# A change to a kernel

A Trainium2 kernel in Tile. Each change is traced through the code before it is run; then its result is given, and at the end why.

## The reference

~~~python
import numpy as np
import jax
import jax.numpy as jnp
def _softmax(x, axis=-1):
    return jax.nn.softmax(x, axis=axis)
def _gelu(x):
    return jax.nn.gelu(x, approximate=True)
def _silu(x):
    return jax.nn.silu(x)
def _sigmoid(x):
    return jax.nn.sigmoid(x)
def _layernorm(x, axis=-1, eps=1e-05):
    m = jnp.mean(x, axis=axis, keepdims=True)
    v = jnp.var(x, axis=axis, keepdims=True)
    return (x - m) / jnp.sqrt(v + eps)
def _scatter_add(tgt, idx, src, axis=0):
    return tgt.at[idx].add(src)
def _segment_sum(src, seg, n):
    return jax.ops.segment_sum(src, seg, n)
kernel_name = 'mk_adaln_d1_jaxref_r8_97f226'
def setup_inputs(seed: int=0):
    np.random.seed(seed)
    _w = jnp.asarray
    def _L0_attn_setup():
        import jax, jax.numpy as jnp
        import numpy as np
        LR = 0.001
        def _mlp(params, h):
            W1, b1, W2, b2 = params
            return jax.nn.silu(h @ W1 + b1) @ W2 + b2
        key = jax.random.key(seed)
        ks = jax.random.split(key, 6)
        B, S, D = (8, 256, 128)
        sc = 1.0 / np.sqrt(D)
        x = jax.random.normal(ks[0], (B, S, D), dtype=jnp.float32)
        W_Q = jax.random.normal(ks[1], (D, D), dtype=jnp.float32) * sc
        W_KV = jax.random.normal(ks[2], (D, 2 * D), dtype=jnp.float32) * sc
        W1 = jax.random.normal(ks[3], (D, D), dtype=jnp.float32) * sc
        b1 = jnp.zeros((D,), dtype=jnp.float32)
        W2 = jax.random.normal(ks[4], (D, D), dtype=jnp.float32) * sc
        b2 = jnp.zeros((D,), dtype=jnp.float32)
        return {'x': x, 'W_Q': W_Q, 'W_KV': W_KV, 'W1': W1, 'b1': b1, 'W2': W2, 'b2': b2}
    _L0_attn_in = _L0_attn_setup()
    def _L0_ffn_setup():
        import jax, jax.numpy as jnp
        import numpy as np
        import math
        D_MODEL, D_FF, N_EXPERTS, TOP_K, N_SHARED = (128, 512, 8, 2, 1)
        B, T = (4, 128)
        SCALE = 1.0 / math.sqrt(N_SHARED + TOP_K / N_EXPERTS)
        key = jax.random.key(seed)
        ks = jax.random.split(key, 10)
        s1 = 1.0 / math.sqrt(D_MODEL)
        s2 = 1.0 / math.sqrt(D_FF)
        return {'x': jax.random.normal(ks[0], (B, T, D_MODEL), dtype=jnp.float32), 'w_router': jax.random.normal(ks[1], (N_EXPERTS, D_MODEL), dtype=jnp.float32) * s1, 'W1': jax.random.normal(ks[2], (N_EXPERTS, D_FF, D_MODEL), dtype=jnp.float32) * s1, 'b1': jax.random.normal(ks[3], (N_EXPERTS, D_FF), dtype=jnp.float32) * 0.02, 'W2': jax.random.normal(ks[4], (N_EXPERTS, D_MODEL, D_FF), dtype=jnp.float32) * s2, 'b2': jax.random.normal(ks[5], (N_EXPERTS, D_MODEL), dtype=jnp.float32) * 0.02, 'Ws1': jax.random.normal(ks[6], (D_FF, D_MODEL), dtype=jnp.float32) * s1, 'bs1': jax.random.normal(ks[7], (D_FF,), dtype=jnp.float32) * 0.02, 'Ws2': jax.random.normal(ks[8], (D_MODEL, D_FF), dtype=jnp.float32) * s2, 'bs2': jax.random.normal(ks[9], (D_MODEL,), dtype=jnp.float32) * 0.02}
    _L0_ffn_in = _L0_ffn_setup()
    _L0_c = _w((lambda *s: np.random.randn(*s).astype(np.float32) * 0.05)(4, 128))
    _L0_wmod = _w((lambda *s: np.random.randn(*s).astype(np.float32) * 0.05)(128, 6 * 128) * 128 ** (-0.5))
    _d = {'L0_attn_x': _L0_attn_in['x'], 'L0_attn_W_Q': _L0_attn_in['W_Q'], 'L0_attn_W_KV': _L0_attn_in['W_KV'], 'L0_attn_W1': _L0_attn_in['W1'], 'L0_attn_b1': _L0_attn_in['b1'], 'L0_attn_W2': _L0_attn_in['W2'], 'L0_attn_b2': _L0_attn_in['b2'], 'L0_ffn_w_router': _L0_ffn_in['w_router'], 'L0_ffn_W1': _L0_ffn_in['W1'], 'L0_ffn_b1': _L0_ffn_in['b1'], 'L0_ffn_W2': _L0_ffn_in['W2'], 'L0_ffn_b2': _L0_ffn_in['b2'], 'L0_ffn_Ws1': _L0_ffn_in['Ws1'], 'L0_ffn_bs1': _L0_ffn_in['bs1'], 'L0_ffn_Ws2': _L0_ffn_in['Ws2'], 'L0_ffn_bs2': _L0_ffn_in['bs2'], 'L0_c': _L0_c, 'L0_wmod': _L0_wmod}
    _x0 = _d['L0_attn_x']
    _d['L0_attn_x'] = jax.random.normal(jax.random.fold_in(jax.random.key(seed), 1), (4, 1024, 128), dtype=_x0.dtype)
    del _x0
    return _d
def reference(L0_attn_x, L0_attn_W_Q, L0_attn_W_KV, L0_attn_W1, L0_attn_b1, L0_attn_W2, L0_attn_b2, L0_ffn_w_router, L0_ffn_W1, L0_ffn_b1, L0_ffn_W2, L0_ffn_b2, L0_ffn_Ws1, L0_ffn_bs1, L0_ffn_Ws2, L0_ffn_bs2, L0_c, L0_wmod):
    def _L0_attn_ref(x, W_Q, W_KV, W1, b1, W2, b2):
        import jax, jax.numpy as jnp
        import numpy as np
        LR = 0.001
        def _mlp(params, h):
            W1, b1, W2, b2 = params
            return jax.nn.silu(h @ W1 + b1) @ W2 + b2
        kv = x @ W_KV
        k, v = jnp.split(kv, 2, axis=-1)
        k = jnp.swapaxes(k, 0, 1)
        v = jnp.swapaxes(v, 0, 1)
        def loss_fn(params, k_t, v_t):
            return jnp.mean((_mlp(params, k_t) - v_t) ** 2)
        def step(params, kvt):
            k_t, v_t = kvt
            g = jax.grad(loss_fn)(params, k_t, v_t)
            new_params = tuple((p - LR * gp for p, gp in zip(params, g)))
            return (new_params, None)
        params, _ = jax.lax.scan(step, (W1, b1, W2, b2), (k, v))
        q = x @ W_Q
        return _mlp(params, q)
    def _L0_ffn_ref(x, w_router, W1, b1, W2, b2, Ws1, bs1, Ws2, bs2):
        import jax, jax.numpy as jnp
        import numpy as np
        import math
        D_MODEL, D_FF, N_EXPERTS, TOP_K, N_SHARED = (128, 512, 8, 2, 1)
        B, T = (4, 128)
        SCALE = 1.0 / math.sqrt(N_SHARED + TOP_K / N_EXPERTS)
        logits = jnp.einsum('btd,ed->bte', x, w_router)
        probs = jax.nn.softmax(logits, axis=-1)
        vals, idx = jax.lax.top_k(probs, TOP_K)
        gates = jnp.sum(jax.nn.one_hot(idx, N_EXPERTS, dtype=x.dtype) * vals[..., None], axis=-2)
        hs = jax.nn.gelu(jnp.einsum('btd,fd->btf', x, Ws1) + bs1)
        acc = jnp.einsum('btf,df->btd', hs, Ws2) + bs2
        h = jax.nn.gelu(jnp.einsum('btd,efd->btef', x, W1) + b1)
        y = jnp.einsum('btef,edf->bted', h, W2) + b2
        acc = acc + jnp.einsum('bted,bte->btd', y, gates)
        return SCALE * acc
    x = L0_attn_x
    mod = (_silu(L0_c) @ L0_wmod).reshape(L0_c.shape[0], 6, 1, -1)
    sa, ca, ga, sb, cb, gb = (mod[:, 0], mod[:, 1], mod[:, 2], mod[:, 3], mod[:, 4], mod[:, 5])
    ga = (2 * (ga >= 0) - 1) * jnp.maximum(jnp.abs(ga), 0.25)
    gb = (2 * (gb >= 0) - 1) * jnp.maximum(jnp.abs(gb), 0.25)
    h = _layernorm(x, axis=-1) * (1 + ca) + sa
    x = x + ga * _L0_attn_ref(h, L0_attn_W_Q, L0_attn_W_KV, L0_attn_W1, L0_attn_b1, L0_attn_W2, L0_attn_b2)
    h = _layernorm(x, axis=-1) * (1 + cb) + sb
    x = x + gb * _L0_ffn_ref(h, L0_ffn_w_router, L0_ffn_W1, L0_ffn_b1, L0_ffn_W2, L0_ffn_b2, L0_ffn_Ws1, L0_ffn_bs1, L0_ffn_Ws2, L0_ffn_bs2)
    return x
_drawn_inputs = setup_inputs
def setup_inputs(seed=0):
    import zlib
    import numpy as np
    out = dict(_drawn_inputs(seed))
    spreads = {'L0_attn_b1': (0.0, 0.558), 'L0_attn_b2': (0.0, 0.332)}
    factors = {'L0_attn_W_KV': 8.0,
     'L0_ffn_b1': 42.401,
     'L0_ffn_b2': 28.111,
     'L0_ffn_bs1': 8.0,
     'L0_ffn_bs2': 8.0}
    for name, (base, spread) in spreads.items():
        noise = np.random.default_rng([zlib.crc32(name.encode()), seed]).standard_normal(out[name].shape)
        drawn = base * np.exp(spread * noise) if base else spread * noise
        out[name] = jnp.asarray(drawn.astype(out[name].dtype))
    for name, factor in factors.items():
        out[name] = (out[name] * factor).astype(out[name].dtype)
    return out
~~~

## The kernel

This version passes the check below. Parts that the changes do not touch are left out, as marked.

~~~python
import math
from contextlib import ExitStack
import concourse.bass as bass
import concourse.tile as tile
from concourse import mybir
from concourse.bass import ts
from concourse.masks import make_identity
from concourse._compat import with_exitstack
F32 = mybir.dt.float32
AF = mybir.ActivationFunctionType
ALU = mybir.AluOpType
AX = mybir.AxisListType
PSUM = bass.MemoryType.PSUM
DRAM = bass.MemoryType.DRAM
P = 128
# ... lines 16 to 20 left out
def kernel_body(
# ... lines 22 to 26 left out
    w1: bass.AP,
    b1: bass.AP,
    w2: bass.AP,
    w2t: bass.AP,
    b2: bass.AP,
# ... lines 32 to 43 left out
):
    nc = tc.nc
    B, S, D = x.shape
    NE = e_b2.shape[0]
    NFC = e_w1t.shape[2] // P
    NX = NE + 1
    NCH = S // P
    NT = B * NCH
    BLK = 4
    NBLK = NT // BLK
    BT = BLK * P
    NTOK = NT * P
# ... lines 56 to 66 stand in the diff
    wpool = ctx.enter_context(tc.tile_pool(name="wpool", bufs=1))
    big = ctx.enter_context(tc.tile_pool(name="big", bufs=1))
    hpool = ctx.enter_context(tc.tile_pool(name="hpool", bufs=1))
    ct_sb = const.tile([P, B], F32, name="ct_sb")
    nc.sync.dma_start(ct_sb, c_t)
    wmod_sb = const.tile([P, 6, D], F32, name="wmod_sb")
# ... lines 73 to 76 left out
    def tok(ap, j):
        b, i = j // half, j % half
        return ap[b, i * BT:(i + 1) * BT, :].rearrange("(c p) d -> p c d", p=P)
    for j in order:
        nc.sync.dma_start(x_sb[:, ts(j, BLK), :], tok(x, j))
    wq_sb = const.tile([P, D], F32, name="wq_sb")
# ... lines 83 to 100 stand in the diff
    sw2 = const.tile([P, NFC, D], F32, name="sw2")
    eb1 = const.tile([P, NX, NFC], F32, name="eb1")
    eb2 = const.tile([P, D], F32, name="eb2")
    nc.vector.memset(eb2, 0.0)
    nc.gpsimd.dma_start(sw1, s_w1t)
    nc.gpsimd.dma_start(sw2, s_w2t)
# ... lines 107 to 110 left out
    ident = const.tile([P, P], F32, name="ident")
    make_identity(nc, ident)
    ones = const.tile([P, P], F32, name="ones")
    nc.vector.memset(ones, 1.0)
    halves = const.tile([P, 2], F32, name="halves")
    nc.vector.memset(halves[:, 0:1], 1.0)
    nc.vector.memset(halves[:, 1:2], 0.5)
    before = const.tile([P, WIN + ADV, B], F32, name="before")
    nc.gpsimd.memset(before, -ALPHA)
    nc.gpsimd.affine_select(
        out=before, in_=before, compare_op=ALU.is_gt, fill=0.0, base=0,
# ... lines 122 to 127 stand in the diff
    for e in range(NE):
        nc.vector.memset(desc[:, :, e:e + 1], float(NE - e))
    mod = const.tile([P, 6, B], F32, name="mod")
    gb_rep = const.tile([P, B, D], F32, name="gb_rep")
    sc_rep = const.tile([P, B, D], F32, name="sc_rep")
    sh_rep = const.tile([P, B, D], F32, name="sh_rep")
    with tc.tile_pool(name="mtmp", bufs=2) as mt, tc.tile_pool(
        name="mps", bufs=1, space=PSUM
    ) as mps:
        sc = mt.tile([P, B], F32, name="sc")
        nc.scalar.activation(sc, ct_sb, AF.Silu)
# ... lines 139 to 141 left out
        nc.vector.tensor_copy(mod, pm)
        for m in (1, 4):
            nc.vector.tensor_scalar_add(mod[:, m, :], mod[:, m, :], 1.0)
        for m in (2, 5):
            g = mod[:, m, :]
            sgn = mt.tile([P, B], F32, name="sgn")
            nc.vector.tensor_scalar(sgn, g, 0.0, 2.0, ALU.is_ge, ALU.mult)
            mag = mt.tile([P, B], F32, name="mag")
            nc.vector.tensor_scalar(mag, g, -1.0, None, ALU.mult)
            nc.vector.tensor_tensor(mag, mag, g, ALU.max)
            nc.vector.tensor_scalar(mag, mag, 0.25, SCALE if m == 5 else 1.0, ALU.max, ALU.mult)
            nc.vector.scalar_tensor_tensor(g, sgn, -1.0, mag, ALU.add, ALU.mult)
        for m, dst in ((5, gb_rep), (4, sc_rep), (3, sh_rep)):
            pg = mps.tile([P, B, D], F32, name="pg", bufs=2)
            for b in range(B):
                dg = mt.tile([P, P], F32, name="dg")
                nc.vector.tensor_scalar(dg, ident, mod[:, m, b:b + 1], None, ALU.mult)
                nc.tensor.matmul(pg[:, b, :], lhsT=ones, rhs=dg, start=True, stop=True)
            nc.vector.tensor_copy(dst, pg)
    mv = const.tile([P, NT, 2], F32, name="mv")
    rstd = const.tile([P, NT], F32, name="rstd")
# ... lines 163 to 167 left out
    def ln_rstd(j0, j1):
        r = rstd[:, j0 * BLK:j1 * BLK]
        nc.scalar.activation(r, mv[:, j0 * BLK:j1 * BLK, 1], AF.Sqrt, bias=eps_sb)
        nc.vector.reciprocal(r, r)
    def ln_apply(pool, psum, j, shift, scale, dst):
        b = j // half
        pt = psum.tile([P, BT], F32, name="pt", bufs=2)
        for i in range(BLK):
            c = j * BLK + i
            xh = pool.tile([P, D], F32, name="xh", bufs=4)
            nc.vector.tensor_scalar(
                xh, x_sb[:, c, :], mv[:, c, 0:1], rstd[:, c:c + 1], ALU.subtract, ALU.mult
            )
            nc.tensor.transpose(pt[:, ts(i, P)], xh, ident)
        nc.scalar.activation(
            dst, pt, AF.Identity, bias=mod[:, shift, b:b + 1], scale=mod[:, scale, b:b + 1]
        )
    hT = hpool.tile([P, NBLK, BT], F32, name="hT")
    with tc.tile_pool(name="scanbig", bufs=1) as sbig, tc.tile_pool(
        name="kdram", bufs=1, space=DRAM
    ) as kdp:
        kT = sbig.tile([P, S, B], F32, name="kT")
        vT = sbig.tile([P, S, B], F32, name="vT")
# ... lines 191 to 196 stand in the diff
            name="a_ps", bufs=2, space=PSUM
        ) as aps:
            for j in order:
                ln_stats(ap_, j)
                ln_rstd(j, j + 1)
            for j in order:
                b, s0 = j // half, (j % half) * BT
                ln_apply(ap_, aps, j, 0, 1, hT[:, j, :])
                for n in range(3):
                    pk = aps.tile([P, BT], F32, name="pk", bufs=3)
                    w = wq_sb if n == 2 else wkv_sb[:, ts(n, D)]
                    nc.tensor.matmul(pk, lhsT=w, rhs=hT[:, j, :], start=True, stop=True)
                    if n == 0:
                        nc.vector.tensor_copy(kT[:, s0:s0 + BT, b], pk)
                    elif n == 1:
                        nc.scalar.copy(vT[:, s0:s0 + BT, b], pk)
                    else:
                        nc.scalar.copy(qT[:, j, :], pk)
                pr = aps.tile([P, BLK, D], F32, name="pr", bufs=2)
                for i in range(BLK):
                    nc.tensor.matmul(
                        pr[:, i, :], lhsT=hT[:, j, ts(i, P)], rhs=wkv_sb[:, 0:D],
                        start=True, stop=True,
                    )
# ... lines 221 to 241 stand in the diff
            name="s_ps", bufs=1, space=PSUM
        ) as sps, tc.manual_schedule():
# ... lines 244 to 295 stand in the diff
                nc.gpsimd.tensor_tensor(ch[:, :, 0:n], cur, old, ALU.subtract)
                nc.gpsimd.tensor_tensor(
                    sq[:, 0, :, 0:n], ch[:, :, 0:n], ch[:, :, 0:n], ALU.mult
                )
                nc.gpsimd.tensor_tensor(sq[:, 1, :, 0:n], cur, cur, ALU.mult)
                for k in range(2):
# ... lines 302 to 435 stand in the diff
        ) as fps:
            worst = fp.tile([P, 4], F32, name="worst")
            nc.vector.tensor_reduce(
                worst, sums.rearrange("p k v q -> p (k v) q"), AX.X, ALU.max
            )
            pf = fps.tile([1, 4, P], F32, name="pf")
            for k in range(4):
                nc.tensor.transpose(pf[:, k, :], worst[:, k:k + 1], ident)
            top = fp.tile([1, 4], F32, name="top")
            nc.vector.tensor_reduce(top, pf, AX.X, ALU.max)
            ok = fp.tile([1, 2], F32, name="ok")
            nc.vector.scalar_tensor_tensor(
                ok, top[:, 2:4], TOL * TOL / NG, top[:, 0:2], ALU.mult, ALU.is_ge
            )
            nc.vector.tensor_tensor(ok[:, 0:1], ok[:, 0:1], ok[:, 1:2], ALU.mult)
# ... lines 451 to 457 stand in the diff
                with tc.For_i(0, S, 1) as t:
                    kt = op_.tile([P, B], F32, name="kt")
                    nc.vector.tensor_copy(kt, kT[:, bass.ds(t, 1), :].rearrange("p s b -> p (s b)"))
# ... lines 461 to 467 stand in the diff
                    nc.scalar.activation(t1, pz, AF.Tanh, bias=u[:, D + 1:D + 2], scale=0.5)
                    m1 = op_.tile([P, B], F32, name="m1")
                    nc.vector.scalar_tensor_tensor(m1, a1, 1.0, t1, ALU.subtract, ALU.mult)
# ... lines 471 to 480 stand in the diff
                        nc.tensor.transpose(pt1[:, k, :], src, ident)
                    r1 = op_.tile([B, 4, D + 1], F32, name="r1")
# ... lines 483 to 489 stand in the diff
                    nc.tensor.matmul(pu1[:, 0:D], lhsT=r1[:, 0, 0:D], rhs=z1, start=True, stop=True)
                    nc.tensor.matmul(
                        pu1[:, D:D + 2], lhsT=z1, rhs=halves[0:B, :], start=True, stop=True
                    )
                    pv1 = ops.tile([P, 2 * D + 1], F32, name="pv1")
                    nc.tensor.matmul(
                        pv1[:, 0:D], lhsT=r1[:, 1, 0:D], rhs=r1[:, 3, 0:D], start=True, stop=True
                    )
                    nc.tensor.matmul(
# ... lines 499 to 520 stand in the diff
                    nc.tensor.transpose(pyt[:, i, :], yg[:, ts(i, P)], ident)
                xs = x_sb[:, ts(j, BLK), :]
                nc.vector.tensor_tensor(xs, pyt, xs, ALU.add)
                ln_stats(bp, j)
    ln_rstd(0, NBLK)
# ... lines 526 to 538 left out
    with tc.tile_pool(name="r_sb", bufs=1) as rp, tc.tile_pool(
        name="r_ps", bufs=2, space=PSUM
    ) as rps:
        pl = rps.tile([P, NT, NE], F32, name="pl", bufs=1)
        for j in range(NBLK):
            b = j // half
            pt = rps.tile([P, BT], F32, name="pt")
            xh = rp.tile([P, BLK, D], F32, name="xh", bufs=2)
            for i in range(BLK):
                c = j * BLK + i
                nc.vector.tensor_scalar(
                    xh[:, i, :], x_sb[:, c, :], mv[:, c, 0:1], rstd[:, c:c + 1],
                    ALU.subtract, ALU.mult,
                )
                nc.tensor.transpose(pt[:, ts(i, P)], xh[:, i, :], ident)
            nc.scalar.activation(
                hT[:, j, :], pt, AF.Identity, bias=mod[:, 3, b:b + 1], scale=mod[:, 4, b:b + 1]
            )
            hr = rp.tile([P, BLK, D], F32, name="hr", bufs=2)
            nc.gpsimd.tensor_tensor(
                hr, xh, sc_rep[:, b:b + 1, :].to_broadcast([P, BLK, D]), ALU.mult
            )
            nc.gpsimd.tensor_tensor(
                hr, hr, sh_rep[:, b:b + 1, :].to_broadcast([P, BLK, D]), ALU.add
# ... lines 563 to 580 left out
        nc.vector.tensor_tensor(pr, pl, wide(mx), ALU.subtract)
        nc.scalar.activation(pr, pr, AF.Exp)
        sm = row("sm")
        nc.vector.tensor_reduce(sm, pr, AX.X, ALU.add)
        nc.vector.reciprocal(sm, sm)
        nc.vector.tensor_tensor(pr, pr, wide(sm), ALU.mult)
        left = pr
        for k in range(TOP_K):
            top = gate[:, k, :]
            nc.vector.tensor_reduce(top, left, AX.X, ALU.max)
            nc.vector.tensor_tensor(hit[k], left, wide(top), ALU.is_equal)
            nc.vector.tensor_tensor(hit[k], hit[k], desc.to_broadcast([P, NT, NE]), ALU.mult)
            nc.vector.tensor_reduce(mx, hit[k], AX.X, ALU.max)
            nc.vector.tensor_tensor(hit[k], hit[k], wide(mx), ALU.is_equal)
            if k + 1 < TOP_K:
                left = full("left")
                nc.vector.scalar_tensor_tensor(left, hit[k], -4.0, pr, ALU.mult, ALU.add)
        taken = full("taken")
        nc.vector.tensor_tensor(taken, hit[0], hit[1], ALU.add)
        nc.vector.tensor_tensor(gpad[:, :, 0:NE], pr, taken, ALU.mult)
    with tc.tile_pool(name="i_sb", bufs=1) as ip, tc.tile_pool(
        name="e_sb", bufs=2
    ) as ep, tc.tile_pool(name="e_ph", bufs=3, space=PSUM) as eph, tc.tile_pool(
        name="e_py", bufs=2, space=PSUM
    ) as epy, tc.tile_pool(name="e_pt", bufs=2, space=PSUM) as ept, tc.tile_pool(
        name="e_pi", bufs=1, space=PSUM
    ) as epi, tc.manual_schedule():
        def small(name, shape, dtype=F32):
            return ip.tile([P, *shape], dtype, name=name)
        ramp = small("ramp", [P], I32)
        nc.gpsimd.iota(ramp, pattern=[[1, P]], base=0, channel_multiplier=0)
# ... lines 612 to 614 left out
        nc.gpsimd.iota(
            row_i, pattern=[[1, TOP_K], [TOP_K * P, NT]], base=1, channel_multiplier=TOP_K
# ... lines 617 to 620 left out
        nc.gpsimd.iota(edge_i, pattern=[[P, NT]], base=0, channel_multiplier=0)
# ... lines 622 to 625 left out
        nc.gpsimd.affine_select(
            out=tri, in_=tri, compare_op=ALU.is_gt, fill=0.0, base=0, pattern=[[1, P]],
# ... lines 628 to 635 left out
        nc.vector.tensor_tensor(taken, hit[0], hit[1], ALU.add)
        nc.vector.tensor_copy(from_(cum[0], 0), taken)
        at, d = 0, 1
        while d < NT:
            nc.vector.tensor_tensor(
                from_(cum[1 - at], 0), from_(cum[at], 0), from_(cum[at], d), ALU.add
            )
            at, d = 1 - at, 2 * d
        inc = from_(cum[at], 0)
# ... lines 645 to 647 left out
        excl = from_(cum[1 - at], 0)
        nc.vector.tensor_tensor(excl, inc, taken, ALU.subtract)
# ... lines 650 to 660 left out
        nc.vector.tensor_reduce(tiles, over, AX.X, ALU.add)
        h0 = NE // 2
        nc.vector.tensor_copy(ends[0][:, h0:h0 + NE], tiles)
        at, d = 0, 1
        while d < NE:
            nc.vector.tensor_tensor(
                ends[1 - at][:, h0:h0 + NE], ends[at][:, h0:h0 + NE],
                ends[at][:, h0 - d:h0 - d + NE], ALU.add,
            )
            at, d = 1 - at, 2 * d
        end = ends[at][:, h0:h0 + NE]
        first_ = small("first", [NE])
        nc.vector.tensor_tensor(first_, end, tiles, ALU.subtract)
        off = small("off", [NE])
        nc.vector.scalar_tensor_tensor(
            off, first_, float(P), cnt[:, 0, :], ALU.mult, ALU.add
        )
        nc.vector.tensor_tensor(
            excl, excl, off.unsqueeze(1).to_broadcast([P, NT, NE]), ALU.add
        )
        place = small("place", [TOP_K, NT])
        for k in range(TOP_K):
            nc.vector.tensor_tensor(hit[k], hit[k], excl, ALU.mult)
            nc.vector.tensor_reduce(place[:, k, :], hit[k], AX.X, ALU.add)
# ... lines 685 to 691 left out
        nc.vector.scalar_tensor_tensor(loc, til, -float(P), place, ALU.mult, ALU.add)
# ... lines 693 to 698 left out
        nc.vector.tensor_reduce(whose, past, AX.X, ALU.add)
# ... lines 700 to 706 left out
        for k, g in groups:
            c = slice(g * GC, (g + 1) * GC)
# ... lines 709 to 719 left out
            for i, of in enumerate((row1, gate)):
                nc.vector.tensor_tensor(
                    val[:, :, i, :], eq, of[:, k, c].unsqueeze(2).to_broadcast([P, GC, NTL]),
                    ALU.mult,
# ... lines 724 to 733 left out
        def first(j):
            hs = ep.tile([P, NFC, BT], F32, name="hs")
            for f in range(NFC):
                ph = eph.tile([P, BT], F32, name="ph")
                nc.tensor.matmul(
                    ph, lhsT=sw1[:, ts(f, P)], rhs=hT[:, j, :], start=True, stop=True
                )
                nc.scalar.activation(
                    hs[:, f, :], ph, AF.Gelu_apprx_tanh, bias=eb1[:, NE, f:f + 1]
                )
            pgt = ept.tile([P, BT], F32, name="pgt", tag="pt")
            for i in range(BLK):
                nc.tensor.transpose(pgt[:, ts(i, P)], gpad[:, j * BLK + i, :], ident)
            gT = ep.tile([P, BT], F32, name="gT")
            nc.scalar.copy(gT, pgt)
            return hs, gT
        def second(j, hs, gT):
            py = epy.tile([P, BLK, D], F32, name="py")
            for i in range(BLK):
                nc.tensor.matmul(py[:, i, :], lhsT=gT[:, ts(i, P)], rhs=eb2, start=True, stop=False)
                for f in range(NFC):
                    nc.tensor.matmul(
                        py[:, i, :], lhsT=hs[:, f, ts(i, P)], rhs=sw2[:, f, :],
                        start=False, stop=(f == NFC - 1),
                    )
            nc.scalar.copy(acc[:, ts(j, BLK), :], py)
        n = 0
        pending = None
        for j in range(NBLK):
            out_ = first(j)
# ... lines 764 to 775 left out
        nc.vector.tensor_scalar(
            none, inv[:, 0, :], 0.0, float(4 * TOP_K * NTOK), ALU.is_equal, ALU.mult
        )
        rows_i = small("rows_i", [NTL], I32)
        nc.vector.scalar_tensor_tensor(
            rows_i, inv[:, 0, :], -1.0, none, ALU.add, ALU.add
# ... lines 782 to 788 left out
        for e in range(NE):
            dst = b1e if e else b1t
            nc.vector.scalar_tensor_tensor(
                dst, whose.unsqueeze(2).to_broadcast([P, NTL, NFC]), float(e),
                eb1[:, e:e + 1, :].to_broadcast([P, NTL, NFC]), ALU.is_equal, ALU.mult,
            )
            if e:
                nc.vector.tensor_tensor(b1t, b1t, b1e, ALU.add)
# ... lines 797 to 802 left out
        def weights(t):
# ... lines 804 to 806 left out
            w2t = ep.tile([P, NFC, D], F32, name="w2t", bufs=4)
            nc.sync.dma_start(
                w2t, e_w2t[:, bass.ds(e, 1), :, :].rearrange("p e c d -> p (e c) d")
            )
            return w1t, w2t
        def turn(t):
            pt = ept.tile([P, P], F32, name="pt2", tag="pt")
            nc.tensor.transpose(pt, xg_bufs[t % 6], ident)
            xT = ep.tile([P, P], F32, name="xT", bufs=3)
            nc.vector.tensor_copy(xT, pt)
            return xT
        def up(t, xT, w1t):
            ph = eph.tile([P, NFC, P], F32, name="ph2", tag="ph")
            hs = ep.tile([P, NFC, P], F32, name="hs2", bufs=3)
            for f in range(NFC):
                nc.tensor.matmul(
                    ph[:, f, :], lhsT=w1t[:, ts(f, P)], rhs=xT, start=True, stop=True
                )
            for f in range(NFC):
                nc.scalar.activation(
                    hs[:, f, :], ph[:, f, :], AF.Gelu_apprx_tanh, bias=b1t[:, t, f:f + 1]
                )
            return hs
        def down(t, hs, w2t):
            py = epy.tile([P, P], F32, name="py2", tag="py")
            for f in range(NFC):
                nc.tensor.matmul(
                    py, lhsT=hs[:, f, :], rhs=w2t[:, f, :], start=(f == 0), stop=(f == NFC - 1)
                )
            yg = ep.tile([P, P], F32, name="yg2", bufs=4)
            nc.vector.tensor_scalar(yg, py, gates[:, t:t + 1], None, ALU.mult)
            w = nc.gpsimd.indirect_dma_start(
# ... lines 839 to 841 left out
                in_=yg[:], in_offset=None, bounds_check=TOP_K * NTOK - 1, oob_is_err=False,
# ... lines 843 to 852 left out
        xT = turn(0)
        prev = None
        for t in range(NTL):
# ... lines 856 to 859 left out
            nxt = turn(t + 1) if t + 1 < NTL else None
            hs = up(t, xT, ws[t][0])
            if prev:
                down(*prev)
            prev = (t, hs, ws[t][1])
# ... lines 865 to 889 left out
def kernel(**inputs):
# ... lines 891 to 927 left out
    shape = inputs["L0_attn_x"].shape
# ... lines 929 to 933 left out
~~~

## The check

Each version is built for the chip and then run in the instruction-level simulator with its race detector on. The run must end, and the outputs must be finite and agree with the reference within bounds. A version can fail by a data race, a semaphore race, a deadlock, NaN or inf, wrong values, a read of memory that it has not written, or a refusal by the build. The simulator fills memory that was never written with NaN and refuses most reads of bytes that still belong to an earlier tile. Tile gives a tile its slot at its first write; tiles of one tag take their slots in the order in which the code first writes them, while other ready work may be reordered; a deadlock over slots is found when the kernel is built.

## Change 1, to the kernel above

~~~diff
--- before.py
+++ after.py
@@ -56,11 +56,14 @@
     NTL = TOP_K * NTOK // P + NE - 1
     WIN = 32
     ADV = 6
+    AHD = ADV
     NG = -(-S // ADV)
     R = WIN * B
     Q = ADV * B
+    C = R + AHD * B
+    NR = S * B
     GL = 32
-    TOL = 2.0 ** -16
+    TOL = 2.0 ** -15
     ALPHA = LR * 2.0 / (B * D)
     SCALE = 1.0 / math.sqrt(N_SHARED + TOP_K / NE)
     const = ctx.enter_context(tc.tile_pool(name="const", bufs=1))
@@ -83,18 +86,20 @@
     nc.scalar.dma_start(wq_sb, w_q)
     wkv_sb = const.tile([P, 2 * D], F32, name="wkv_sb")
     nc.scalar.dma_start(wkv_sb, w_kv)
+    a_bufs = [wpool.tile([P, D], F32, name=f"a{i}") for i in range(2)]
+    c_bufs = [wpool.tile([P, D], F32, name=f"c{i}") for i in range(2)]
     u_bufs = [wpool.tile([P, D + 2], F32, name=f"u{i}") for i in range(2)]
-    v_bufs = [wpool.tile([P, 2 * D + 1], F32, name=f"v{i}") for i in range(2)]
-    def load_params(u, v):
-        nc.scalar.dma_start(u[:, 0:D], w1)
+    v_bufs = [wpool.tile([P, D + 1], F32, name=f"v{i}") for i in range(2)]
+    def load_params(wa, wc, u, v):
+        nc.scalar.dma_start(wa, w1)
         nc.scalar.dma_start(u[:, D:D + 1], b1.rearrange("(p o) -> p o", o=1))
-        nc.scalar.dma_start(v[:, 0:D], w2)
-        nc.scalar.dma_start(v[:, D:2 * D], w2t)
-        nc.scalar.dma_start(v[:, 2 * D:2 * D + 1], b2.rearrange("(p o) -> p o", o=1))
+        nc.scalar.dma_start(wc, w2)
+        nc.scalar.dma_start(v[:, 0:D], w2t)
+        nc.scalar.dma_start(v[:, D:D + 1], b2.rearrange("(p o) -> p o", o=1))
         nc.vector.tensor_scalar(u[:, D + 1:D + 2], u[:, D:D + 1], 0.5, None, ALU.mult)
     def other(bufs, w):
         return bufs[0] if w is bufs[1] else bufs[1]
-    load_params(u_bufs[0], v_bufs[0])
+    load_params(a_bufs[0], c_bufs[0], u_bufs[0], v_bufs[0])
     wr_sb = const.tile([P, NE], F32, name="wr_sb")
     nc.gpsimd.dma_start(wr_sb, w_router_t)
     sw1 = const.tile([P, NFC * P], F32, name="sw1")
@@ -122,6 +127,8 @@
         pattern=[[B, WIN + ADV], [0, B]], channel_multiplier=-1,
     )
     before = before.rearrange("p s b -> p (s b)")
+    minus = const.tile([P, 1], F32, name="minus")
+    nc.vector.memset(minus, -ALPHA)
     eps_sb = const.tile([P, 1], F32, name="eps_sb")
     nc.vector.memset(eps_sb, EPS)
     desc = const.tile([P, 1, NE], F32, name="desc")
@@ -191,6 +198,7 @@
         qT = sbig.tile([P, NBLK, BT], F32, name="qT")
         k_dram = kdp.tile([S * B, D], F32, name="k_dram")
         k_tok = k_dram.rearrange("(s b) d -> b s d", b=B)
+        g_dram = kdp.tile([NR, NR], F32, name="g_dram")
         kc = kT.rearrange("p s b -> p (s b)")
         vc = vT.rearrange("p s b -> p (s b)")
         with tc.tile_pool(name="a_sb", bufs=2) as ap_, tc.tile_pool(
@@ -221,21 +229,48 @@
                 kr = ap_.tile([P, BLK, D], F32, name="kr")
                 nc.vector.tensor_copy(kr, pr)
                 nc.sync.dma_start(tok(k_tok, j), kr)
+            GW = Q + C + P
+            gw_bufs = [ap_.tile([P, P + GW], F32, name=f"gw{i}", bufs=1) for i in range(3)]
+            for gw in gw_bufs:
+                nc.gpsimd.memset(gw[:, 0:P], 0.0)
+            for r in range(NR // P):
+                c0, c1 = r * P, min(r * P + GW, NR)
+                pg = aps.tile([P, GW], F32, name="pgk", tag="pk", bufs=3)
+                nc.tensor.matmul(
+                    pg[:, 0:c1 - c0], lhsT=kc[:, c0:c0 + P], rhs=kc[:, c0:c1],
+                    start=True, stop=True,
+                )
+                gw = gw_bufs[r % 3]
+                nc.vector.scalar_tensor_tensor(
+                    gw[:, P:2 * P], pg[:, 0:P], 1.0, before[:, 0:P], ALU.add, ALU.mult
+                )
+                if c1 > c0 + P:
+                    nc.scalar.activation(
+                        gw[:, 2 * P:P + c1 - c0], pg[:, P:c1 - c0], AF.Identity,
+                        bias=minus, scale=-ALPHA,
+                    )
+                z0 = P if r == 0 else 0
+                nc.sync.dma_start(
+                    g_dram[c0:c0 + P, c0 - P + z0:c1], gw[:, z0:P + c1 - c0]
+                )
         def span(i):
             return max(0, (i + 1) * ADV - WIN), min((i + 1) * ADV, S)
         NI = -(-(S + WIN) // ADV) - 1
         FIRST = ADV - WIN % ADV
         LG = 1 + (S - FIRST) // ADV
+        PF = 6
         assert (S - FIRST) % ADV == 0
         ad_bufs = [const.tile([P, D + 1], F32, name=f"ad{i}") for i in range(2)]
-        hm_bufs = [const.tile([P, R], F32, name=f"hm{i}") for i in range(2)]
-        k_rows = [sbig.tile([P, GL, D], F32, name=f"k_row{i}") for i in range(2)]
+        nm_bufs = [const.tile([P, C], F32, name=f"nm{i}") for i in range(2)]
+        k_rows = [sbig.tile([P, GL, D + 2], F32, name=f"k_row{i}") for i in range(2)]
         dl_bufs = [const.tile([P, D], F32, name=f"dl{i}") for i in range(2)]
         el_bufs = [const.tile([P, D], F32, name=f"el{i}") for i in range(2)]
         for i in range(2):
             nc.vector.memset(ad_bufs[i], 1.0)
-            for t in (hm_bufs[i], dl_bufs[i], el_bufs[i], k_rows[i]):
+            for t in (nm_bufs[i], dl_bufs[i], el_bufs[i], k_rows[i]):
                 nc.gpsimd.memset(t, 0.0)
+            nc.gpsimd.memset(k_rows[i][:, :, D:D + 1], 1.0)
+            nc.gpsimd.memset(k_rows[i][:, :, D + 1:D + 2], 0.5)
         sums = const.tile([P, 2, 2, Q], F32, name="sums")
         nc.gpsimd.memset(sums, 0.0)
         with tc.tile_pool(name="s_sb", bufs=2) as sp_, tc.tile_pool(
@@ -244,52 +279,60 @@
             def load_keys(c):
                 t, g0, g1 = k_rows[c % 2], c * GL, min((c + 1) * GL, LG)
                 if c == 0:
-                    nc.sync.dma_start(t[0:FIRST * B, 0, :], k_dram[0:FIRST * B, :])
+                    nc.sync.dma_start(t[0:FIRST * B, 0, 0:D], k_dram[0:FIRST * B, :])
                 lo = max(g0, 1)
                 r0 = (FIRST + (lo - 1) * ADV) * B
                 nc.sync.dma_start(
-                    t[0:Q, lo - g0:g1 - g0, :],
+                    t[0:Q, lo - g0:g1 - g0, 0:D],
                     k_dram[r0:r0 + (g1 - lo) * Q, :].rearrange("(g r) d -> r g d", r=Q),
                 )
             def leaving(first):
                 g = (first + ADV - FIRST) // ADV
                 return k_rows[g // GL % 2][:, g % GL, :]
-            def products(i):
+            def load_products(i):
                 (op, pe), (o, e) = span(i - 1), span(i)
-                ro, rn, q = (pe - op) * B, (e - o) * B, (o - op) * B
-                pg = sps.tile([P, R], F32, name="pg", tag="g", bufs=2)
+                el = min(e + AHD, S)
+                gm = sp_.tile([P, C], F32, name="gm", bufs=PF + 1)
+                nc.sync.dma_start(
+                    gm[0:(pe - op) * B, 0:(el - o) * B], g_dram[op * B:pe * B, o * B:el * B]
+                )
+                return gm
+            def base(i, wa, alone):
+                o, e = span(i)
+                n = (min(e + AHD, S) - o) * B
+                z = sps.tile([P, C], F32, name="z")
                 nc.tensor.matmul(
-                    pg[0:ro, 0:rn], lhsT=kc[:, op * B:pe * B], rhs=kc[:, o * B:e * B],
-                    start=True, stop=True,
-                )
-                def mask():
-                    gm = sp_.tile([P, R], F32, name="gm")
-                    nc.vector.scalar_tensor_tensor(
-                        gm[0:ro, 0:rn], pg[0:ro, 0:rn], 1.0, before[0:ro, q:q + rn],
-                        ALU.add, ALU.mult,
-                    )
-                    return gm
-                return mask
-            def base(i, u, alone):
+                    z[:, 0:n], lhsT=wa, rhs=kc[:, o * B:o * B + n], start=True, stop=alone
+                )
+                return z
+            def values(i, v):
                 o, e = span(i)
-                z = sps.tile([P, R], F32, name="z")
+                n = (min(e + AHD, S) - o) * B
+                vb = sp_.tile([P, C], F32, name="vb")
+                nc.gpsimd.tensor_scalar(
+                    vb[:, 0:n], vc[:, o * B:o * B + n], v[:, D:D + 1], None, ALU.subtract
+                )
+                return vb
+            def leave_u(first, dl):
+                pu = sps.tile([P, 2 * D + 2], F32, name="pu")
                 nc.tensor.matmul(
-                    z[:, 0:(e - o) * B], lhsT=u[:, 0:D], rhs=kc[:, o * B:e * B],
-                    start=True, stop=alone,
-                )
-                return z
-            def leave_u(first, dl):
-                pu = sps.tile([P, D + 2], F32, name="pu")
-                nc.tensor.matmul(
-                    pu[:, 0:D], lhsT=leaving(first), rhs=dl, start=True, stop=True
-                )
-                nc.tensor.matmul(pu[:, D:D + 2], lhsT=dl, rhs=halves, start=True, stop=True)
+                    pu[:, 0:D + 2], lhsT=dl, rhs=leaving(first), start=True, stop=True
+                )
                 return pu
             def leave_v(ad, el):
-                pv = sps.tile([P, 2 * D + 1], F32, name="pv")
-                nc.tensor.matmul(pv[:, 0:D], lhsT=ad[:, 0:D], rhs=el, start=True, stop=True)
-                nc.tensor.matmul(pv[:, D:2 * D + 1], lhsT=el, rhs=ad, start=True, stop=True)
+                pv = sps.tile([P, 2 * D + 2], F32, name="pv")
+                nc.tensor.matmul(pv[:, 0:D + 1], lhsT=el, rhs=ad, start=True, stop=True)
                 return pv
+            def update(bufs, w, p):
+                new, n = other(bufs, w), w.shape[1]
+                nc.vector.scalar_tensor_tensor(new, p[:, 0:n], -ALPHA, w, ALU.mult, ALU.add)
+                return new
+            def turn(p, w):
+                nc.tensor.transpose(p[:, D + 2:2 * D + 2], w[:, 0:D], ident)
+            def turned(bufs, w, p):
+                new = other(bufs, w)
+                nc.scalar.copy(new, p[:, D + 2:2 * D + 2])
+                return new
             def add_changes(cur, old, n):
                 sq = sp_.tile([P, 2, 2, Q], F32, name="sq")
                 ch = sp_.tile([P, 2, Q], F32, name="ch")
@@ -302,134 +345,126 @@
                     nc.gpsimd.tensor_tensor(
                         sums[:, k, :, 0:n], sums[:, k, :, 0:n], sq[:, k, :, 0:n], ALU.add
                     )
-            def update(bufs, w, p):
-                new = other(bufs, w)
-                nc.vector.scalar_tensor_tensor(new, p, -ALPHA, w, ALU.mult, ALU.add)
-                return new
             load_keys(0)
+            gms = {i: load_products(i) for i in range(1, PF + 1)}
             load_keys(1)
-            u, v = u_bufs[0], v_bufs[0]
-            z = base(0, u, True)
-            prev = gm = ph = pv = changes = None
+            wa, wc, u, v = a_bufs[0], c_bufs[0], u_bufs[0], v_bufs[0]
+            pt = sps.tile([P, 2 * D + 2], F32, name="pu")
+            turn(pt, wa)
+            nc.vector.tensor_copy(u[:, 0:D], pt[:, D + 2:2 * D + 2])
+            z = base(0, wa, True)
+            vb = values(0, v)
+            prev = pn = ph = None
             for i in range(NI):
                 o, e = span(i)
                 op, pe = span(i - 1) if i else (0, 0)
-                on = span(i + 1)[0] if i + 1 < NI else S
+                on, en = span(i + 1) if i + 1 < NI else (S, S)
                 ro, rn, q, qn = (pe - op) * B, (e - o) * B, (o - op) * B, (on - o) * B
-                cols = slice(q, q + rn)
+                rc, nx = (min(e + AHD, S) - o) * B, (en - on) * B
                 last = i + 1 == NI
+                y = sps.tile([P, C + P], F32, name="y")
                 da = sps.tile([P, D], F32, name="da")
                 if prev:
                     ae_p, ad_p, er_p, dz_p, q_p = prev
                     nc.tensor.matmul(
-                        z[:, 0:rn], lhsT=dz_p[0:ro, :], rhs=gm[0:ro, 0:rn],
+                        z[:, 0:rc], lhsT=dz_p[0:ro, :], rhs=gms.pop(i)[0:ro, 0:rc],
                         start=False, stop=True,
                     )
-                    hm, old = hm_bufs[i % 2], (pe - o) * B
+                    nm = nm_bufs[i % 2]
+                    nc.vector.scalar_tensor_tensor(
+                        nm[0:ro, 0:rn], pn[0:ro, 0:rn], 1.0, before[0:ro, q:q + rn],
+                        ALU.add, ALU.mult,
+                    )
+                    hm = sp_.tile([P, R], F32, name="hm")
                     nc.vector.tensor_tensor(
-                        hm[0:ro, 0:old], ph[0:ro, 0:old], before[0:ro, q:ro], ALU.mult
-                    )
-                if pv is not None:
-                    v = update(v_bufs, v, pv)
-                    pv = None
-                vb = sp_.tile([P, R], F32, name="vb")
-                nc.gpsimd.tensor_scalar(
-                    vb[:, 0:rn], vc[:, o * B:e * B], v[:, 2 * D:2 * D + 1], None, ALU.subtract
-                )
-                if changes:
-                    add_changes(*changes)
+                        hm[0:ro, 0:rn], ph[0:ro, 0:rn], before[0:ro, q:q + rn], ALU.mult
+                    )
+                    nc.tensor.matmul(
+                        y[:, 0:rc], lhsT=er_p[0:ro, :], rhs=nm[0:ro, 0:rc],
+                        start=True, stop=False,
+                    )
+                if i + PF < NI and i:
+                    gms[i + PF] = load_products(i + PF)
+                if q:
+                    pu = leave_u(op, dl)
+                    pv = leave_v(ad_p, el)
+                    u_new = update(u_bufs, u, pu)
+                ae = sp_.tile([P, 2, C], F32, name="ae", bufs=4)
+                at, et = ae[:, 0, :], ae[:, 1, :]
+                nc.scalar.activation(at[:, 0:rc], z[:, 0:rc], AF.Silu, bias=u[:, D:D + 1])
+                th = sp_.tile([P, R], F32, name="th")
+                nc.scalar.activation(
+                    th[:, 0:rn], z[:, 0:rn], AF.Tanh, bias=u[:, D + 1:D + 2], scale=0.5
+                )
+                mT = sp_.tile([P, R], F32, name="mT")
+                nc.vector.scalar_tensor_tensor(
+                    mT[:, 0:rn], at[:, 0:rn], 1.0, th[:, 0:rn], ALU.subtract, ALU.mult
+                )
+                nc.tensor.matmul(
+                    y[:, 0:rc], lhsT=wc, rhs=at[:, 0:rc], start=not prev, stop=True
+                )
+                tr = sps.tile([P, 2, P], F32, name="tr")
+                nc.tensor.transpose(tr[0:rn, 0, :], at[:, 0:rn], ident)
+                ad = ad_bufs[i % 2]
+                nc.scalar.copy(ad[0:rn, 0:D], tr[0:rn, 0, :])
                 if not last:
-                    mask = products(i + 1)
-                    gm = mask()
+                    pn = sps.tile([P, R], F32, name="pn", tag="g", bufs=2)
+                    nc.tensor.matmul(
+                        pn[0:rn, 0:nx], lhsT=at[:, 0:rn], rhs=at[:, qn:qn + nx],
+                        start=True, stop=True,
+                    )
                 if q:
-                    u_new = update(u_bufs, u, leave_u(op, dl))
+                    turn(pu, u_new)
+                    wa = turned(a_bufs, wa, pu)
                 if prev:
                     nc.tensor.matmul(
                         da[0:rn, :], lhsT=hm[0:ro, 0:rn], rhs=ad_p[0:ro, 0:D],
                         start=True, stop=False,
                     )
-                ae = ae_n if q else sp_.tile([P, 2, Q + R], F32, name="ae", bufs=4)
-                at, et = ae[:, 0, :], ae[:, 1, :]
-                nc.scalar.activation(at[:, cols], z[:, 0:rn], AF.Silu, bias=u[:, D:D + 1])
-                th = sp_.tile([P, R], F32, name="th")
-                nc.scalar.activation(
-                    th[:, 0:rn], z[:, 0:rn], AF.Tanh, bias=u[:, D + 1:D + 2], scale=0.5
-                )
-                y = sps.tile([P, 2 * P], F32, name="y")
-                if prev:
-                    pn = sps.tile([P, R], F32, name="pn", tag="g", bufs=2)
-                    nc.tensor.matmul(
-                        pn[0:ro, 0:rn], lhsT=at[:, 0:ro], rhs=at[:, cols], start=True, stop=True
-                    )
-                    nm = sp_.tile([P, R], F32, name="nm")
-                    nc.vector.scalar_tensor_tensor(
-                        nm[0:ro, 0:rn], pn[0:ro, 0:rn], 1.0, before[0:ro, cols],
-                        ALU.add, ALU.mult,
-                    )
-                nc.tensor.matmul(
-                    y[:, 0:rn], lhsT=v[:, 0:D], rhs=at[:, cols], start=True, stop=not prev
-                )
-                tr = sps.tile([P, 2, P], F32, name="tr")
-                nc.tensor.transpose(tr[0:rn, 0, :], at[:, cols], ident)
-                ad = ad_bufs[i % 2]
-                nc.scalar.copy(ad[0:rn, 0:D], tr[0:rn, 0, :])
-                mT = sp_.tile([P, R], F32, name="mT")
-                nc.vector.scalar_tensor_tensor(
-                    mT[:, 0:rn], at[:, cols], 1.0, th[:, 0:rn], ALU.subtract, ALU.mult
-                )
-                if prev:
-                    nc.tensor.matmul(
-                        y[:, 0:rn], lhsT=er_p[0:ro, :], rhs=nm[0:ro, 0:rn],
-                        start=False, stop=True,
-                    )
                 nc.tensor.transpose(tr[0:rn, 1, :], mT[:, 0:rn], ident)
-                if q:
-                    pv = leave_v(ad_p, el)
-                nc.vector.tensor_tensor(et[:, cols], y[:, 0:rn], vb[:, 0:rn], ALU.subtract)
+                nc.vector.tensor_tensor(et[:, 0:rc], y[:, 0:rc], vb[:, 0:rc], ALU.subtract)
+                v_new = update(v_bufs, v, pv) if q else v
                 dr = sp_.tile([P, D], F32, name="dr")
                 nc.vector.scalar_tensor_tensor(
                     dr[0:rn, :], ad[0:rn, 0:D], 1.0, tr[0:rn, 1, :], ALU.add, ALU.subtract
                 )
                 nc.tensor.matmul(
-                    da[0:rn, :], lhsT=et[:, cols], rhs=v[:, D:2 * D],
-                    start=not prev, stop=True,
-                )
-                nc.tensor.transpose(y[0:rn, P:2 * P], et[:, cols], ident)
+                    da[0:rn, :], lhsT=et[:, 0:rn], rhs=v[:, 0:D], start=not prev, stop=True
+                )
+                nc.tensor.transpose(y[0:rn, C:C + P], et[:, 0:rn], ident)
                 er = sp_.tile([P, D], F32, name="er")
-                nc.scalar.copy(er[0:rn, :], y[0:rn, P:2 * P])
+                nc.scalar.copy(er[0:rn, :], y[0:rn, C:C + P])
                 dz = sp_.tile([P, D], F32, name="dz")
                 nc.vector.scalar_tensor_tensor(
                     dz[0:rn, :], da[0:rn, :], 0.5, dr[0:rn, :], ALU.mult, ALU.mult
                 )
-                if q:
-                    u = u_new
                 if not last:
-                    left = (e - on) * B
                     ph = sps.tile([P, R], F32, name="ph", tag="g", bufs=2)
                     nc.tensor.matmul(
-                        ph[0:rn, 0:left], lhsT=et[:, cols], rhs=et[:, q + qn:q + rn],
+                        ph[0:rn, 0:nx], lhsT=et[:, 0:rn], rhs=et[:, qn:qn + nx],
                         start=True, stop=True,
                     )
-                    z = base(i + 1, u, False)
+                    z = base(i + 1, wa, False)
+                if q:
+                    turn(pv, v_new)
+                    wc = turned(c_bufs, wc, pv)
+                    u, v = u_new, v_new
+                if not last:
+                    vb = values(i + 1, v)
                 if qn:
                     dl, el = dl_bufs[i % 2], el_bufs[i % 2]
                     nc.gpsimd.tensor_copy(dl[0:qn, :], dz[0:qn, :])
                     nc.gpsimd.tensor_copy(el[0:qn, :], er[0:qn, :])
-                if not last and qn:
-                    ae_n = sp_.tile([P, 2, Q + R], F32, name="ae", bufs=4)
-                    nc.gpsimd.tensor_copy(ae_n[:, :, 0:qn], ae[:, :, q:q + qn])
-                changes = None
-                if prev and qn:
-                    changes = (ae[:, :, q:q + qn], ae_p[:, :, q_p + q:q_p + q + qn], qn)
+                    if prev:
+                        add_changes(ae[:, :, 0:qn], ae_p[:, :, q:q + qn], qn)
                 prev = (ae, ad, er, dz, q)
                 if i >= GL and i % GL == WIN // ADV + 1 and (i // GL + 1) * GL < LG:
                     load_keys(i // GL + 1)
-            if changes:
-                add_changes(*changes)
-            if pv is not None:
-                v = update(v_bufs, v, pv)
-            u = update(u_bufs, u, leave_u(o, dl))
-            v = update(v_bufs, v, leave_v(ad, el))
+            pu, pv = leave_u(o, dl), leave_v(ad, el)
+            u, v = update(u_bufs, u, pu), update(v_bufs, v, pv)
+            turn(pu, u)
+            turn(pv, v)
+            wa, wc = turned(a_bufs, wa, pu), turned(c_bufs, wc, pv)
         flag = const.tile([1, 1], mybir.dt.int32, name="flag")
         with tc.tile_pool(name="f_sb", bufs=1) as fp, tc.tile_pool(
             name="f_ps", bufs=1, space=PSUM
@@ -451,7 +486,7 @@
             nc.vector.tensor_scalar(flag, ok[:, 0:1], -1.0, 1.0, ALU.mult, ALU.add)
         again = nc.values_load(flag[0:1, 0:1], min_val=0, max_val=1)
         with tc.If(again > 0):
-            load_params(u, v)
+            load_params(wa, wc, u, v)
             with tc.tile_pool(name="o_sb", bufs=1) as op_, tc.tile_pool(
                 name="o_ps", bufs=1, space=PSUM
             ) as ops:
@@ -461,7 +496,7 @@
                     vt = op_.tile([P, B], F32, name="vt")
                     nc.vector.tensor_copy(vt, vT[:, bass.ds(t, 1), :].rearrange("p s b -> p (s b)"))
                     pz = ops.tile([P, B], F32, name="pz1")
-                    nc.tensor.matmul(pz, lhsT=u[:, 0:D], rhs=kt, start=True, stop=True)
+                    nc.tensor.matmul(pz, lhsT=wa, rhs=kt, start=True, stop=True)
                     a1 = op_.tile([P, B], F32, name="a1")
                     nc.scalar.activation(a1, pz, AF.Silu, bias=u[:, D:D + 1])
                     t1 = op_.tile([P, B], F32, name="t1")
@@ -471,10 +506,10 @@
                     d1 = op_.tile([P, B], F32, name="d1")
                     nc.vector.scalar_tensor_tensor(d1, a1, 1.0, m1, ALU.add, ALU.subtract)
                     py = ops.tile([P, B], F32, name="py1")
-                    nc.tensor.matmul(py, lhsT=v[:, 0:D], rhs=a1, start=True, stop=True)
+                    nc.tensor.matmul(py, lhsT=wc, rhs=a1, start=True, stop=True)
                     e1 = op_.tile([P, B], F32, name="e1")
                     nc.vector.scalar_tensor_tensor(
-                        e1, py, v[:, 2 * D:2 * D + 1], vt, ALU.add, ALU.subtract
+                        e1, py, v[:, D:D + 1], vt, ALU.add, ALU.subtract
                     )
                     pt1 = ops.tile([B, 4, D], F32, name="pt1")
                     for k, src in enumerate((kt, a1, d1, e1)):
@@ -483,7 +518,7 @@
                     nc.vector.memset(r1, 1.0)
                     nc.vector.tensor_copy(r1[:, :, 0:D], pt1)
                     pd = ops.tile([B, D], F32, name="pd")
-                    nc.tensor.matmul(pd, lhsT=e1, rhs=v[:, D:2 * D], start=True, stop=True)
+                    nc.tensor.matmul(pd, lhsT=e1, rhs=v[:, 0:D], start=True, stop=True)
                     z1 = op_.tile([B, D], F32, name="z1")
                     nc.vector.scalar_tensor_tensor(z1, pd, 0.5, r1[:, 2, 0:D], ALU.mult, ALU.mult)
                     pu1 = ops.tile([P, D + 2], F32, name="pu1")
@@ -499,22 +534,25 @@
                         pv1[:, D:2 * D + 1], lhsT=r1[:, 3, 0:D], rhs=r1[:, 1, :],
                         start=True, stop=True,
                     )
-                    nc.vector.scalar_tensor_tensor(u, pu1, -ALPHA, u, ALU.mult, ALU.add)
-                    nc.vector.scalar_tensor_tensor(v, pv1, -ALPHA, v, ALU.mult, ALU.add)
+                    for w, p in (
+                        (wa, pu1[:, 0:D]), (u[:, D:D + 2], pu1[:, D:D + 2]),
+                        (wc, pv1[:, 0:D]), (v, pv1[:, D:2 * D + 1]),
+                    ):
+                        nc.vector.scalar_tensor_tensor(w, p, -ALPHA, w, ALU.mult, ALU.add)
         with tc.tile_pool(name="b_sb", bufs=2) as bp, tc.tile_pool(
             name="b_ps", bufs=2, space=PSUM
         ) as bps:
             for j in range(NBLK):
                 b = j // half
                 pz = bps.tile([P, BT], F32, name="pz")
-                nc.tensor.matmul(pz, lhsT=u[:, 0:D], rhs=qT[:, j, :], start=True, stop=True)
+                nc.tensor.matmul(pz, lhsT=wa, rhs=qT[:, j, :], start=True, stop=True)
                 aq = bp.tile([P, BT], F32, name="aq")
                 nc.scalar.activation(aq, pz, AF.Silu, bias=u[:, D:D + 1])
                 py = bps.tile([P, BT], F32, name="py")
-                nc.tensor.matmul(py, lhsT=v[:, 0:D], rhs=aq, start=True, stop=True)
+                nc.tensor.matmul(py, lhsT=wc, rhs=aq, start=True, stop=True)
                 yg = bp.tile([P, BT], F32, name="yg")
                 nc.vector.tensor_scalar(
-                    yg, py, v[:, 2 * D:2 * D + 1], mod[:, 2, b:b + 1], ALU.add, ALU.mult
+                    yg, py, v[:, D:D + 1], mod[:, 2, b:b + 1], ALU.add, ALU.mult
                 )
                 pyt = bps.tile([P, BLK, D], F32, name="pyt")
                 for i in range(BLK):
~~~

### Trace

**1. The diff, hunk by hunk.**
- Constants: `AHD = 6`, `C = 128 + 24 = 152`, `NR = 4096`; `TOL` doubles.
- Parameters: new `a_bufs` and `c_bufs`; `v_bufs` shrink to D+1; `load_params` no longer fills `u[:, 0:D]`.
- `minus` [P,1] holds -ALPHA.
- `g_dram` [4096,4096] in the DRAM pool.
- Gram loop: tag `pk`, `gw0..2`, 32 DMAs into `g_dram`.
- Scan buffers: `nm_bufs` [P,152]; `k_rows` gains columns D and D+1.
- Helpers: `load_products`, `base`, `values`, `leave_u`, `leave_v`, `turn`, `turned`.
- Scan body: window-local indices with 24 lookahead columns; products `pn` and `ph` are made one trip early.
- Fallback and final MLP: `wa`, `wc`, `v[:, D:D+1]`.

**2. Are all `g_dram` bytes written before a read?** GW = 24+152+128 = 304. Row block r writes columns c0-128 to min(c0+304, 4096); r=0 starts at 0 through `z0 = P`. The source widths agree: `gw[:, z0:P + c1 - c0]`. A read takes rows op\*4 to pe\*4 and columns o\*4 to el\*4. In a steady trip el = op+44, so the last column is below op\*4+176. The lowest row block has c0 >= op\*4-127, so it covers up to op\*4+177 at least. On the low side, a second block has c0' <= op\*4+127, and c0'-128 lies below o\*4. The last block has c0=3968 and c1=4096, with zeros from 3840. Early trips have op=0 and el at most 44 when the next row block first enters, inside 304. Both edges are covered.

**3. Does the stored mask match the old one?** `before` keeps -ALPHA where 4s > p. The diagonal block applies it from a block start that is a multiple of 4, giving strictly later steps. Columns past the block are all later, and Identity gives -ALPHA\*pg - ALPHA. Columns before it are zero. This equals the old `(pg + 1) * before`. The DMA of `gw0` from r=0 and the rewrite at r=3 touch one tile, so the dependency is tracked.

**4. PSUM.** In `a_ps`, pt 2, pk 3 and pr 2 make 7; [P,304] is 1216 bytes, inside a slot. In `s_ps`, z, pu, pv, y, da and tr make 6, and g makes 2: 8 banks. Does the initial `pt = sps.tile(..., name="pu")` need a ninth? Lists such as `ad_bufs` rely on names being distinct tags, so it takes the `pu` tag. `y` is 280 words and `pu` 258, each under 512.

**5. Slots in written order under `manual_schedule`.** `g`: pn(i) and ph(i) are read by nm and hm at the start of i+1, before pn(i+1) and ph(i+1) are written. z(i+1) follows Silu and Tanh of z(i). pu and pv are finally read by `turned` within the trip. `gm` has 7 slots: loads 1..6 precede the loop, trip 1 loads 7, and trip 2 loads 8 after `gms.pop(1)` was used in trip 1. The last load is i+6=174, and NI=175. No write waits on a later read.

**6. First trip, i=0.** o=0, e=6, rn=24, rc=48. `turn(pt, wa)` and the copy fill `u[:, 0:D]`; b1 and its half come from `load_params`. z has 48 columns, vb 48. `y` uses `start=not prev`, True. pn takes `at[:, 0:24]` with columns 0:48, where nx=48, inside rc. da starts with et. `base(1)` leaves z open with 72 columns.

**7. Trip 1.** ro=24, rn=48, rc=72. The gm tile is 24 by 72, exactly what the z matmul reads. nm writes 0:48, yet the matmul reads `nm[0:ro, 0:rc]`. Are columns 48:72 written? `nm_bufs` are zeroed over all 152 columns. Does an older wider trip leave stale values there? rn grows until 128 and columns 128:152 stay zero. At i=169, rn=128 and rc=144. At i=170, e=1024, o=994, and rn=rc=120. No stale column is read.

**8. Accumulation.** y: the er matmul has start=True, then wc has start=False over the same columns. z is opened by `base` and closed by gm, and no other group uses its bank. da: hm then et, the same rows. The transpose into `y[0:rn, C:C+P]` needs et, so y was read first. The Trainium skill's PSUM page says `first_mm` clears bits and not data, so closed values in pu, y and tr survive the later transpose in their bank.

**9. Weight states.** At trip i, `leave_u(op, dl)` takes tokens op to o, first at i=5 with q=16. `dl` was set at i=4 with qn=16. `base(i+1, wa)` needs tokens before o, and `wa` was turned above it. The bias `u` switches only at the end, matching z(i). wc, v and `values(i+1, v)` follow the same rule. No half-updated pair appears.

**10. Orientation.** `lhsT=dl, rhs=leaving` gives [hidden, din | 1 | 0.5], the layout of u. `lhsT=el, rhs=ad` gives [out, hidden | 1], the layout of v, because ad column D stays 1.0. `turn` yields w1 and w2 as `lhsT` needs. dl and el rows past qn are zero, so ones in unused key rows add nothing. `load_keys` writes only 0:D, so columns D and D+1 survive.

**11. Is the fixed point kept?** nm and hm now use activations one trip old. The masks and `+1` terms are unchanged at convergence. ALPHA is 3.9e-6 and keys are around 8, so cross products times ALPHA are about 0.003. About five trips plus the lookahead contract this strongly. If they do not, `add_changes(ae[:, :, 0:qn], ae_p[:, :, q:q+qn], qn)` compares the same tokens and the flag sends the run to the sequential loop. The looser TOL is still a relative 3e-5.

**12. Last trip and chunks.** i=174 has o=1018 and qn=24. `leaving(1018)` is g=170 in chunk 5, loaded at i=134, when leaving was already at g=129. The closing updates precede both turns.

**13. Fallback.** It uses wa, wc, `u[:, D:]` and v; `u[:, 0:D]` is never read there. The four update widths are 128, 2, 128 and 129, each matching its slice of pu1 or pv1.

**14. Same-bank access.** pu: PE, then DVE in `update`, then PE in `turn`, which needs u_new, then ACT. pv repeats this. Both are data-dependent chains. ACT and DVE read tr, and the tracker orders same-bank pairs within a tensor.

**15. Space and engines.** gm adds about 3 KiB, gw 5 KiB in a closed scope, wpool 1 KiB. The growth is small. GpSimd touches only SBUF. The longest moving operand is 304 columns.

**16. Weighing.** No fault was found. The riskiest new access is `nm[0:ro, 0:rc]` beyond rn, closed by the memset over `nm_bufs[i]`; next is the `g_dram` band, closed by `GW = Q + C + P`. What remains open is convergence at the new lag and the unseen SBUF total. The forecast is a pass.

Verdict before the run: it passes the check (chance of passing: 84 in 100).

### Result

The version passed the check. It also gave the right result on a Trainium2 chip.

## Why change 1 passed

A near version produced NaN or inf:

~~~text
NonfiniteError: g_dram_229 has 128 nan elements, 0.6578947368421052%
~~~

From that version to this one:

~~~diff
--- before.py
+++ after.py
@@ -230,5 +230,5 @@
                 nc.vector.tensor_copy(kr, pr)
                 nc.sync.dma_start(tok(k_tok, j), kr)
-            GW = C + P
+            GW = Q + C + P
             gw_bufs = [ap_.tile([P, P + GW], F32, name=f"gw{i}", bufs=1) for i in range(3)]
             for gw in gw_bufs:
~~~

The easiest place to break was the band kept in `g_dram`. In a steady trip `load_products` reads 128 rows from `op * B` and columns `o * B:el * B`, which end at 4·op + 176. A row block starting at c0 is written only to `min(r * P + GW, NR)`. The window start can lie up to 120 rows into its block (op even, op mod 32 = 30), so the block must reach c0 + 296. `GW = Q + C + P` gives 24 + 152 + 128 = 304.

The near version's `C + P` gives 280, which fails once the window starts more than 104 rows into a block. The first such trip is i=10, with op=28: rows 112 to 239, columns 136 to 287. Rows 112 to 127 belong to block 0, written only to column 279, so 16 rows by 8 columns are unwritten, 128 elements. The window is 128 × 152 = 19456 elements, and 128 of those is the printed 0.6578947 percent. A start of 120 would also miss 8 × 16 = 128, but later.

The rule is the check's: the simulator fills never-written memory with NaN. The added `Q` covers all such starts. The low side is covered by the zero columns `gw[:, 0:P]`.

The trace in hindsight. The forecast was right. Step 2 decided it: the general bound c0 >= op\*4-127 with GW = 304 gives coverage to op\*4+177, one more than the 176 needed.

Step 2 also has a false line: "Early trips have op=0 and el at most 44 when the next row block first enters". The second block first enters at i=6, where op=4, pe=36 and el=48. With op=0, el is at most 42. Column 192 is still inside 304, so the conclusion stands. Step 15 is also wrong that the longest moving operand is 304 columns: `rhs=qT[:, j, :]` in the final MLP has 512, which still fits one bank; 304 is the longest among the new matmuls.

Step 4 inferred the tag rule for `pu`, step 11 estimated convergence, and step 15 lacked the full SBUF total. The pass settles that the build fits and that the values agree on these inputs. It does not show whether the fallback branch ran.

To carry over. When a kernel stores a banded matrix by row blocks and reads it through a sliding window, compare the band width with the window's far column at the latest start inside a block, not only at an aligned start.
